# A change to a kernel

A Trainium2 kernel in raw Bass for eight cores. Each change is traced through the code before it is run; then its result is given, and at the end why.

## The inputs

From the reference program:

~~~python
kernel_name = 'mk_sandwich_d1_jaxref_2048_f7ac39'
def setup_inputs(seed: int = 0):
    np.random.seed(seed)
    _w = jnp.asarray
    def _L0_attn_setup():
        import jax, jax.numpy as jnp
        import numpy as np
        D_MODEL = 2048
        NUM_HEADS = 16
        DILATION = 2
        SEG = 512
        HEAD_DIM = D_MODEL // NUM_HEADS
        def _dilated_attention(x):
            B, N, D = x.shape
            w, r, H, hd = (SEG, DILATION, NUM_HEADS, HEAD_DIM)
            pad = -N % w
            x = jnp.pad(x, ((0, 0), (0, pad), (0, 0)))
            Np = N + pad
            nseg = Np // w
            s = w // r
            xs = x.reshape(B, nseg, w, H, hd).transpose(0, 1, 3, 2, 4)
            offsets = jnp.arange(H) % r
            idx = offsets[:, None] + jnp.arange(s)[None, :] * r
            g = jnp.take_along_axis(xs, idx[None, None, :, :, None], axis=3)
            scale = jnp.asarray(hd, x.dtype) ** (-0.5)
            scores = jnp.einsum('bnhqd,bnhkd->bnhqk', g, g) * scale
            attn = jax.nn.softmax(scores, axis=-1)
            out = jnp.einsum('bnhqk,bnhkd->bnhqd', attn, g)
            out_full = jnp.zeros((B, nseg, H, w, hd), dtype=x.dtype)
            out_full = out_full.at[:, :, jnp.arange(H)[:, None], idx, :].set(out)
            out_full = out_full.transpose(0, 1, 3, 2, 4).reshape(B, Np, D)
            return out_full[:, :N, :]
        key = jax.random.key(seed)
        x = jax.random.normal(key, (4, 8192, D_MODEL), dtype=jnp.float32)
        return {'x': x}
    _L0_attn_in = _L0_attn_setup()
    def _L0_ffn_setup():
        import jax, jax.numpy as jnp
        import numpy as np
        TOP_K = 2
        key = jax.random.key(seed)
        ks = jax.random.split(key, 6)
        B, S, H, F, E = (1, 2048, 2048, 1408, 8)
        Fs = 2 * F
        std = jnp.float32(0.02)
        return {'hidden_states': jax.random.normal(ks[0], (B, S, H), jnp.float32), 'gate_weight': jax.random.normal(ks[1], (E, H), jnp.float32) * std, 'gate_up_weights': jax.random.normal(ks[2], (E, 2 * F, H), jnp.float32) * std, 'down_weights': jax.random.normal(ks[3], (E, H, F), jnp.float32) * std, 'shared_gate_up': jax.random.normal(ks[4], (2 * Fs, H), jnp.float32) * std, 'shared_down': jax.random.normal(ks[5], (H, Fs), jnp.float32) * std}
    _L0_ffn_in = _L0_ffn_setup()
    _d = {
        "L0_attn_x": _L0_attn_in["x"],
        "L0_ffn_gate_weight": _L0_ffn_in["gate_weight"],
        "L0_ffn_gate_up_weights": _L0_ffn_in["gate_up_weights"],
        "L0_ffn_down_weights": _L0_ffn_in["down_weights"],
        "L0_ffn_shared_gate_up": _L0_ffn_in["shared_gate_up"],
        "L0_ffn_shared_down": _L0_ffn_in["shared_down"],
    }
    _x0 = _d["L0_attn_x"]
    _d["L0_attn_x"] = jax.random.normal(jax.random.fold_in(jax.random.key(seed), 1), (16, 2048, 2048), dtype=_x0.dtype)
    del _x0
    return _d
~~~

## The kernel

This version passes the check below. Parts that the changes do not touch are left out, as marked.

~~~python
import numpy as np
import ml_dtypes
from contextlib import ExitStack
import concourse.bass as bass
import concourse.mybir as mybir
# ... lines 6 to 11 stand in the diff
AX = mybir.AxisListType
D = 2048
T = 4096
TB = 256
NG = T // TB
HC = 16
NHG = 8
F = 1408
NF = 11
NE = 8
NR = 2 * T // TB + NE - 1
NB = 2 * NG + NR
R0 = NG
S0 = NG + NR
EPS = 1e-5
SCL = 128.0 ** -0.5
OOB = float(1 << 20)
VP = 130
C_W8, C_KB, C_JB, C_PC = 0, 16, 32, 72
C_N = C_PC + NF
def build_program():
    nc = bass.Bass("TRN2", target_bir_lowering=False)
    x_in = nc.dram_tensor("x", [T, D], F32, kind="ExternalInput").ap()
    wgu_in = nc.dram_tensor("wgu_in", [NE * NF * 128, 4096], F32, kind="ExternalInput").ap()
    wdn_in = nc.dram_tensor("wdn_in", [NE * 4 * 128, NF * 512], F32, kind="ExternalInput").ap()
    sgu_in = nc.dram_tensor("sgu_in", [2 * NF * 128, 4096], F32, kind="ExternalInput").ap()
    sdn_in = nc.dram_tensor("sdn_in", [2 * 4 * 128, NF * 512], F32, kind="ExternalInput").ap()
# ... lines 39 to 56 stand in the diff
        return nc.alloc_sbuf_tensor_at(name, [128, cols], dt, offset=at), at
    wgu = [sb(f"wgu{i}", 4096, BF16)[0] for i in range(NF)]
    wdn = [sb(f"wdn{i}", NF * 512, BF16)[0] for i in range(4)]
    xT, _ = sb("xT", HC * TB, BF16)
    act, _ = sb("act", NF * TB, BF16)
# ... lines 62 to 68 stand in the diff
        xb.append(a)
        xb_at.append(at)
    pex, pts = [], []
    for i in range(2):
        a, at = sb(f"pex{i}", 512, BF16)
        pex.append(a)
        if i == 0:
            tab_at = at
# ... lines 77 to 89 left out
    fy, fr1, fr2, fx1 = [], [], [], []
    for i, at in enumerate((slot0, slot1)):
        fy.append(sb(f"fy{i}", D, F32, at)[0])
        fr1.append(sb(f"fra{i}", D, F32, at + 8192)[0])
# ... lines 94 to 110 stand in the diff
    ln2, _ = sb("ln2", 16, F32)
    ln3, _ = sb("ln3", 8, F32)
    nmx, _ = sb("nmx", 16, F32)
    lg, _ = sb("lg", 16, F32)
    ex, _ = sb("ex", 16, F32)
    ra, _ = sb("ra", 16, F32)
    rb, _ = sb("rb", 16, F32)
    rc, _ = sb("rc", 16, F32)
    m1, _ = sb("m1", 16, F32)
    m2, _ = sb("m2", 16, F32)
    msk, _ = sb("msk", 16, BF16)
    rsm, _ = sb("rsm", 16, F32)
    cnt, _ = sb("cnt", 8, F32)
# ... lines 124 to 130 stand in the diff
        return bass.AP(t, off, [[t.shape[1], 128]] + [list(d) for d in dims])
    def drm(t, off, dims):
        return bass.AP(t.tensor, off, [list(d) for d in dims])
    IDN = cmat[:, 0:128]
    UPP = cmat[:, 128:256]
    ONE = cmat[:, 256:384]
    with ExitStack() as ctx:
        En = ctx.enter_context
        ps = [En(nc.psum_tensor(f"ps{i}", [128, 512], F32)) for i in range(8)]
        pst = [p[:, :].bitcast(BF16).tensor for p in ps]
        GU = [0, 1]
# ... lines 142 to 153 stand in the diff
        v_own, v_nm, v_av, v_act, v_xn = (sem("v_own"), sem("v_nm"), sem("v_av"),
# ... lines 155 to 169 stand in the diff
        d_xn2 = [sem(f"d_xn2s{i}") for i in range(2)]
        d_xts = sem("d_xts")
        d_ys = [sem(f"d_ys{i}") for i in range(3)]
        d_fl = [sem(f"d_fl{i}") for i in range(2)]
        d_xtl = sem("d_xtl")
        d_out = [sem(f"d_out{i}") for i in range(2)]
        def w_loads(B):
            return 1 if B < R0 else (B - R0 + 2 if B < S0 else NR + 2)
        block = En(nc.Block(no_gpsimd_drain=True))
        @block.tensor
        def _(t):
            def attn_transposes(g, tt):
                t.wait_ge(v_xn, g + 1)
                bank = (TPB, SB[0])[tt]
                if g > 0:
                    t.wait_ge(a_xt, 4 * (g - 2) + 1 + tt if g >= 2 else 0)
# ... lines 186 to 189 left out
            def scores(k, h):
                t.wait_ge(a_nt, 2 * (k + 1))
                if h == 1 and k >= 2:
                    t.wait_ge(v_lg, k - 1)
                if h == 2 and k >= 2:
                    t.wait_ge(a_xt, 4 * (k - 1))
                if h >= 3:
                    t.wait_ge(a_exp, 8 * k + h - 2)
                bank = ps[SB[h % 3]]
# ... lines 199 to 203 left out
            def prob_transposes(k, h):
                t.wait_ge(a_exp, 8 * k + h + 1)
# ... lines 206 to 213 left out
            def attn_out(k, h):
# ... lines 215 to 217 left out
                else:
                    t.wait_ge(v_av, 8 * k + h - 1)
                bank = ps[DN[h % 2]]
# ... lines 221 to 227 left out
            def gate_up(B, i):
# ... lines 229 to 231 left out
                if i == 0:
                    if B < S0:
                        t.wait_ge(a_xt, 4 * (B + 1))
                    else:
                        t.wait_ge(d_xtl, 16 * (B - S0 + 1))
                bank = ps[GU[n % 2]]
# ... lines 238 to 244 left out
            def down(B, i):
# ... lines 246 to 248 left out
                if n >= 2:
                    if n - 2 < 8 * S0:
                        t.wait_ge(a_dn, n - 1)
                    else:
                        t.wait_ge(v_ya, n - 1 - 8 * S0)
                if B + 2 < NG and i < 2:
                    t.wait_ge(v_av, 8 * (B + 2) + 7 + i)
                if i == 0:
                    t.wait_ge(v_act, NF * B + NF - 1)
                bank = ps[DN[n % 2]]
# ... lines 259 to 266 left out
            def block_transposes(j, b):
                k = j + 1
                tt, half = divmod(b, 2)
                if j < R0:
                    t.wait_ge(v_xn2, 2 * j + tt + 1)
                else:
                    t.wait_ge(d_xr[j % 2], 32 * ((j - R0) // 2 + 1))
                if b == 0:
                    t.wait_ge(a_xt, 4 * j)
                    t.wait_ge(a_pt, 8 * min(k + 1, NG))
                    t.wait_ge(a_nt, 2 * min(k + 1, NG))
# ... lines 278 to 284 stand in the diff
                                              tt * D + half * 1024 + h * 128 + 128], IDN)
                i.then_inc(p_xt, 1)
            def gate(g):
                t.wait_ge(a_xt, 4 * (g + 1))
                for tt in range(2):
                    for hc in range(HC):
                        i = t.matmul(ps[SB[1]][:, tt * 8: tt * 8 + 8],
# ... lines 292 to 295 left out
            def ranks(g):
                t.wait_ge(v_msk, g + 1)
                t.wait_ge(a_xt, 4 * (g + 1))
                bank = ps[SB[2]]
                t.matmul(bank[:, 0:8], UPP, msk[:, 0:8], start=True, stop=True)
                t.matmul(bank[:, 8:16], UPP, msk[:, 8:16], start=True, stop=False)
                t.matmul(bank[:, 8:16], ONE, msk[:, 0:8], start=False, stop=True)
# ... lines 303 to 308 stand in the diff
            attn_transposes(0, 1)
            for k in range(NB + 2):
                B = k - 2
                for i in range(NF):
                    if k < NG and i < 8:
                        scores(k, i)
                    if k < NG and 2 <= i < 10:
                        prob_transposes(k, i - 2)
                    if k < NG and i >= 3:
# ... lines 318 to 323 stand in the diff
                    if 1 <= i <= 4 and 1 <= k <= S0:
                        block_transposes(k - 1, i - 1)
                    if i in (5, 6) and k + 1 < NG:
# ... lines 327 to 332 stand in the diff
        def _(s):
            def silu_part(B, i):
                n = NF * B + i
                s.wait_ge(p_gu, n + 1)
                s.wait_ge(v_act, max(0, n - 1))
                src = ps[GU[n % 2]][:, 0:256]
                if B < R0:
# ... lines 340 to 342 left out
            def attn_evict(g, tt):
                bank = (TPB, SB[0])[tt]
                s.wait_ge(p_nt, 2 * g + tt + 1)
                s.activation(apx(xnT, tt * 128, [[256, 8], [1, 128]]),
                             apx(pst[bank], 0, [[128, 8], [1, 128]]), AF.Copy).then_inc(a_nt, 1)
            def prob_evict(k, h):
                s.wait_ge(p_pt, 8 * k + h + 1)
                s.wait_ge(p_av, max(0, 8 * k + h - 1))
                s.activation(pts[h % 2][:, :], apx(pst[TPB], 0, [[1, 512]]),
                             AF.Copy).then_inc(a_pt, 1)
            def exps(k, h):
# ... lines 354 to 360 left out
                i.then_inc(a_exp, 1)
            def down_evict(B, i):
# ... lines 363 to 366 left out
                s.activation(ys[q % 3][:, (i % 2) * 512: (i % 2) * 512 + 512],
                             ps[DN[n % 2]][:, :], AF.Copy).then_inc(a_dn, 1)
            def block_evict(j, b):
                tt, half = divmod(b, 2)
                s.wait_ge(p_xt, 4 * j + b + 1)
                if b == 0 and j >= 1:
# ... lines 373 to 379 stand in the diff
                    a = yat[k % 2][:, tt * 1024:(tt + 1) * 1024]
                    s.activation(a, a, AF.Identity, bias=ln2[:, 14 + tt: 15 + tt],
# ... lines 382 to 388 stand in the diff
                s.wait_ge(v_ln4, n + 1)
                s.activation(fr1[tt][:, :], fx1[tt][:, :], AF.Identity,
                             bias=ln3[:, 6 + tt: 7 + tt]).then_inc(a_res, 1)
# ... lines 392 to 423 left out
        def _(v):
            own = [0]
            def mark(i):
                i.then_inc(v_own, 1)
                own[0] += 1
            def settle():
                v.wait_ge(v_own, own[0])
# ... lines 431 to 443 left out
            def row_max(k, h):
                o = 4 * (h % 3)
                v.wait_ge(p_sc, 8 * k + h + 1)
                mark(v.tensor_reduce(nmx[:, o: o + 2],
                                     apx(ps[SB[h % 3]], 0, [[256, 2], [1, 256]]),
                                     axis=AX.X, op=ALU.max, negate=True))
                settle()
                v.tensor_scalar(nmx[:, o + 2: o + 4], nmx[:, o: o + 2], SCL, None,
                                op0=ALU.mult).then_inc(v_nm, 1)
            def act_part(B, i):
                n = NF * B + i
                bank = ps[GU[n % 2]]
                v.wait_ge(a_sil, n + 1)
                if B < R0:
# ... lines 458 to 461 left out
                    v.scalar_tensor_tensor(act[:, i * 256:(i + 1) * 256], sga[:, :], 0.5,
                                           bank[:, 256:512], op0=ALU.mult,
                                           op1=ALU.mult).then_inc(v_act, 1)
                else:
                    v.tensor_tensor(act[:, i * 256:(i + 1) * 256], sil[n % 2][:, :],
                                    bank[:, 256:512], op=ALU.mult).then_inc(v_act, 1)
            def attn_evict(k, h):
                bank = ps[DN[h % 2]]
                v.wait_ge(p_av, 8 * k + h + 1)
                if h == 0 and k >= 2:
                    v.wait_ge(d_xn2[k % 2], 32 * (k // 2))
# ... lines 473 to 476 left out
                v.tensor_tensor(apx(yat[k % 2], h * 128, [[1024, 2], [1, 128]]),
                                apx(bank, 0, [[129, 2], [1, 128]]),
                                apx(nmx, 12 + 2 * (h % 2), [[1, 2], [0, 128]]),
                                op=ALU.mult).then_inc(v_av, 1)
# ... lines 481 to 498 left out
            def attn_tail(k):
                y, x = yat[k % 2], xb[k % 2]
                own_half, other = (k % 2) * 1024, (1 - k % 2) * 1024
                v.wait_ge(v_av, 8 * k + 8)
# ... lines 503 to 521 left out
            def attn_tail2(k):
# ... lines 523 to 527 left out
                for tt in range(2):
                    a = x[:, tt * D + own_half: tt * D + own_half + 1024]
                    v.wait_ge(a_yn, 2 * k + tt + 1)
                    v.tensor_tensor(a, y[:, tt * 1024:(tt + 1) * 1024], a,
                                    op=ALU.add).then_inc(v_x1, 1)
# ... lines 533 to 540 left out
                mark(v.tensor_scalar(rsm[:, 12:14], apx(ln3, 1, [[2, 2]]), EPS, None, op0=ALU.add))
                inv_sqrt(ln3[:, 4:6], 2)
                for tt in range(2):
                    v.tensor_scalar(xr[k % 2][:, tt * D:(tt + 1) * D], x[:, tt * D:(tt + 1) * D],
                                    ln3[:, 2 * tt: 2 * tt + 1], ln3[:, 4 + tt: 5 + tt],
                                    op0=ALU.subtract, op1=ALU.mult).then_inc(v_xn2, 1)
            W8 = apx(cst, C_W8, [[8, 2], [1, 8]])
            def two(buf):
                return apx(buf, 0, [[8, 2], [1, 8]])
            def per_tile(buf, o):
# ... lines 551 to 557 stand in the diff
                    v.wait_ge(v_lg, g + 1)
                    mark(v.tensor_reduce(rsm[:, 0:2], two(lg), axis=AX.X, op=ALU.max))
                    settle()
                    v.wait_ge(a_rex, g)
                    v.tensor_tensor(two(ra), two(lg), per_tile(rsm, 0),
                                    op=ALU.subtract).then_inc(v_rd, 1)
                if n == 1:
                    v.wait_ge(v_rd, g + 1)
                    mark(v.scalar_tensor_tensor(two(rb), two(ra), 0.0, W8,
                                                op0=ALU.is_ge, op1=ALU.mult))
# ... lines 568 to 586 left out
                if n == 5:
# ... lines 588 to 591 left out
                    v.tensor_tensor(msk[:, :], m1[:, :], m2[:, :], op=ALU.add).then_inc(v_msk, 1)
            def route_place(g):
                v.wait_ge(a_rex, g + 1)
                bank = ps[SB[2]]
# ... lines 596 to 600 left out
                for c in range(2):
                    mark(v.tensor_scalar(eid[:, 32 * c + 2 * g: 32 * c + 2 * g + 2],
                                         rsm[:, 2 + 4 * c: 4 + 4 * c], -1.0, 8.0,
                                         op0=ALU.mult, op1=ALU.add))
                settle()
                mark(v.tensor_tensor(cmb[:, 32 + 2 * g: 34 + 2 * g], rsm[:, 10:12],
                                     cmb[:, 2 * g: 2 * g + 2], op=ALU.mult))
                v.wait_ge(p_rank, g + 1)
                mark(v.tensor_tensor(two(rc), apx(bank, 0, [[8, 2], [1, 8]]),
                                     apx(cnt, 0, [[0, 2], [1, 8]]), op=ALU.add))
                settle()
                v.tensor_tensor(cnt[:, :], cnt[:, :], bank[:, 16:24],
                                op=ALU.add).then_inc(v_rk, 1)
# ... lines 614 to 633 stand in the diff
                return apx(tbe, n * 40, [[1, NR], [0, NE]])
            def exv(n):
                return apx(tbe, n * 40, [[0, NR], [1, NE]])
            def blocks_table():
                v.wait_ge(v_rk, NG)
                A3 = apx(tmpa, 0, [[NE, NR], [1, NE]])
                B3 = apx(tmpb, 0, [[NE, NR], [1, NE]])
                mark(v.tensor_tensor(apx(tmpc, 0, [[16, NE], [1, 16]]),
                                     apx(cnt, 0, [[1, NE], [0, 16]]),
                                     apx(cst, C_KB, [[0, NE], [1, 16]]), op=ALU.is_gt))
                settle()
                mark(v.tensor_reduce(tb(0, 8), apx(tmpc, 0, [[16, NE], [1, 16]]),
                                     axis=AX.X, op=ALU.add))
# ... lines 647 to 684 left out
                i.then_inc(v_wix, 1)
                mark(v.tensor_tensor(B3, A3, apx(cnt, 0, [[0, NR], [1, NE]]), op=ALU.mult))
                mark(v.tensor_tensor(tb(9), cst[:, C_JB: C_JB + NR], tb(6), op=ALU.subtract))
                settle()
                mark(v.tensor_reduce(tb(10), B3, axis=AX.X, op=ALU.add))
                mark(v.tensor_scalar(tb(9), tb(9), float(TB), None, op0=ALU.mult))
                settle()
                mark(v.tensor_tensor(tb(10), tb(10), tb(9), op=ALU.subtract))
                mark(v.scalar_tensor_tensor(tb(9), tb(3), float(T), tb(9),
# ... lines 694 to 709 stand in the diff
                                     apx(cst, C_JB, [[0, 64], [1, NE]]), op=ALU.is_equal))
# ... lines 711 to 728 stand in the diff
                n = 8 * B + i
                a = fy[tt][:, h4 * 512:(h4 + 1) * 512]
                settle()
                v.wait_ge(p_dn, n + 1)
                v.tensor_tensor(a, a, ps[DN[n % 2]][:, :], op=ALU.add).then_inc(v_ya, 1)
                v.wait_ge(v_ya, n + 1 - 8 * S0)
                mark(v.bn_stats(st1[:, i * 6:(i + 1) * 6], a))
            def last_stats(g, tt):
                settle()
                mark(v.bn_aggr(ln3[:, 2 * tt: 2 * tt + 2], st1[:, tt * 24:(tt + 1) * 24]))
                settle()
                mark(v.tensor_scalar(rsm[:, 12:13], ln3[:, 2 * tt + 1: 2 * tt + 2], EPS, None,
                                     op0=ALU.add))
                inv_sqrt(ln3[:, 4 + tt: 5 + tt], 1)
# ... lines 743 to 753 stand in the diff
            for c in range(8):
                ln1_stats(0, c)
            ln1_apply(0)
            for k in range(NB + 2):
                B = k - 2
                for i in range(NF + 1):
# ... lines 760 to 766 left out
                        ln1_stats(k + 1, i - 3)
                    if 2 <= k < NG + 1:
                        if 1 <= i <= 6:
# ... lines 770 to 791 stand in the diff
                    ln1_apply(k + 1)
                if k < NG:
                    attn_tail2(k)
                if 1 <= k <= NG:
                    logits(k - 1)
                if B >= S0:
                    for i in range(8):
# ... lines 799 to 813 stand in the diff
                for tt in range(2):
                    g.dma_start(xb[n % 2][:, tt * D:(tt + 1) * D],
                                x_in[n * TB + tt * 128: n * TB + tt * 128 + 128, :]
                                ).then_inc(d_x[n % 2], 16)
# ... lines 818 to 830 left out
            def load_routed(j, i):
                r = j - R0
                ix = bass.IndirectOffsetOnAxis(wix[:, r * 15 + i: r * 15 + i + 1], 0)
                if i < NF:
                    g.indirect_dma_start(wgu[i][:, :], None, wgu_in[:, :], ix,
                                         bounds_check=top_gu,
                                         oob_is_err=False).then_inc(d_w[i], 16)
                else:
# ... lines 839 to 870 stand in the diff
                if n >= 2:
                    g.wait_ge(v_out, n - 1)
                for c in range(2):
                    g.indirect_dma_start(
                        (fr1, fr2)[c][tt][:, :], None, yr_d[:, :],
                        bass.IndirectOffsetOnAxis(rpo[:, 32 * c + n: 32 * c + n + 1], 0),
                        bounds_check=top_yr, oob_is_err=False).then_inc(d_fr[tt], 16)
            load_x(0)
            g.dma_start(gts[:, :], gate_in[:, :]).then_inc(d_gts, 16)
# ... lines 880 to 906 stand in the diff
                slab_free(S0 - 1, i)
                load_shared(1, i)
            g.wait_ge(v_rpo, 1)
            n_half = 4 * S0
# ... lines 911 to 915 left out
        def _(y):
# ... lines 917 to 926 left out
            def store_xt(g):
                y.wait_ge(a_xt, 4 * (g + 1))
# ... lines 929 to 934 left out
            def load_last(n):
                tt = n % 2
                if n >= 2:
                    y.wait_ge(v_out, n - 1)
                    y.wait_ge(d_out[tt], 16 * (n // 2))
                y.dma_start(fy[tt][:, :], ysh_d[n * 128:(n + 1) * 128, :]).then_inc(d_fl[tt], 16)
                y.dma_start(fx1[tt][:, :], x1_d[n * 128:(n + 1) * 128, :]).then_inc(d_fl[tt], 16)
            def load_xt(g):
                y.wait_ge(p_gu, NF * (S0 + g))
                y.dma_start(xT[:, :], xt_d[g * 128:(g + 1) * 128, :]).then_inc(d_xtl, 16)
            def store_out(n):
                tt = n % 2
                y.wait_ge(v_out, n + 1)
                y.dma_start(out[n * 128:(n + 1) * 128, :], fy[tt][:, :]).then_inc(d_out[tt], 16)
            y.dma_start(cmat[:, :], cmat_in[:, :]).then_inc(d_cst, 16)
            y.dma_start(cst[:, :], cst_in[:, :]).then_inc(d_cst, 16)
            y.dma_start(tok[:, :], tok_in[:, :]).then_inc(d_cst, 16)
            for k in range(S0 + 2):
# ... lines 953 to 960 left out
                if k < NG:
                    store_rows(k, x1_d, xb[k % 2], v_x1, d_x1[k % 2])
                if B >= 0 and k < S0 + 1:
# ... lines 964 to 969 stand in the diff
            n_half = 4 * R0
            y.wait_ge(d_ys[0], 16 * len(range(0, n_half, 3)))
            y.wait_ge(d_ys[1], 16 * len(range(1, n_half, 3)))
            y.wait_ge(d_ys[2], 16 * len(range(2, n_half, 3)))
            y.wait_ge(a_xt, 4 * S0)
            load_xt(0)
            store_half(S0 - 1, 3)
            load_last(0)
            n_half = 4 * S0
# ... lines 979 to 996 left out
def _rows():
    seg = np.concatenate([np.arange(0, 512, 2), np.arange(1, 512, 2)])
    return np.concatenate([s * 512 + seg for s in range(T // 512)])
def _constants():
    cmat = np.zeros((128, 384), np.float32)
    cmat[:, 0:128] = np.eye(128)
    cmat[:, 128:256] = np.triu(np.ones((128, 128)), 1)
    cmat[:, 256:384] = 1.0
    p = np.arange(128)[:, None]
    cst = np.zeros((128, C_N), np.float32)
    cst[:, C_W8:C_W8 + 16] = np.tile(8 - np.arange(8), 2)
# ... lines 1008 to 1015 stand in the diff
    return np.ascontiguousarray(w.transpose(0, 2, 5, 4, 1, 3)).reshape(n * NF * 128, 4096)
def _down_slabs(w, cols):
    n = w.shape[0]
    w = w[:, cols, :].reshape(n, 4, 512, NF, 128)
    return np.ascontiguousarray(w.transpose(0, 1, 4, 3, 2)).reshape(n * 4 * 128, NF * 512)
def kernel(L0_attn_x, L0_ffn_gate_weight, L0_ffn_gate_up_weights,
           L0_ffn_down_weights, L0_ffn_shared_gate_up, L0_ffn_shared_down):
    cols, rows = _columns(), _rows()
    x = np.asarray(L0_attn_x, dtype=np.float32)
    wgu = _gate_up_slabs(np.asarray(L0_ffn_gate_up_weights, dtype=np.float32), cols)
    wdn = _down_slabs(np.asarray(L0_ffn_down_weights, dtype=np.float32), cols)
    sg = np.asarray(L0_ffn_shared_gate_up, dtype=np.float32)
    sg = sg.reshape(2, 2, F, D).transpose(1, 0, 2, 3).reshape(2, 2 * F, D)
    sgu = _gate_up_slabs(sg, cols)
    sd = np.asarray(L0_ffn_shared_down, dtype=np.float32)
# ... lines 1031 to 1044 stand in the diff
        oc = np.asarray(res.results[c]["out"])
        inv = np.empty((T, D), dtype=np.float32)
        inv[np.ix_(rows, cols)] = oc
        outs.append(inv.reshape(2, 2048, D))
    return np.concatenate(outs, axis=0)
~~~

## The check

Each version is built for the chip and then run in the instruction-level simulator with its race detector on. The run must end, and the outputs must be finite and agree with the reference within bounds. A version can fail by a data race, a semaphore race, a deadlock, NaN or inf, wrong values, a read of memory that it has not written, or a refusal by the build. The simulator fills memory that was never written with NaN and refuses most reads of bytes that still belong to an earlier tile. The race detector takes semaphore waits and drains, with what follows from them, as order. Queue order serves between TensorE's matmuls and transposes, except in the row-tile case below; on another engine it does not order a compute instruction's write after an earlier compute instruction's read, whatever the distance. It also counts as data races, when nothing orders them, two engines on one PSUM bank and 32-partition quadrant, reads included; two matmuls from different row tiles of one tiling mode into one bank and quadrant; and two Pool instructions in which different Q7 cores both read or both write the same 16 partitions, the cores being counted from each operand's start partition. A wait on an engine's compute instruction covers its earlier compute instructions. Most reads of SBUF or PSUM bytes last written under another tensor's name are refused, padding included.

## Change 1, to the kernel above

~~~diff
--- before.py
+++ after.py
@@ -6,6 +6,7 @@
 from concourse.bass_utils import run_bass_kernel_spmd
 F32 = mybir.dt.float32
 BF16 = mybir.dt.bfloat16
+F16 = mybir.dt.float16
 I32 = mybir.dt.int32
 AF = mybir.ActivationFunctionType
 ALU = mybir.AluOpType
@@ -39,18 +40,18 @@
     gate_in = nc.dram_tensor("gate_in", [128, HC * NE], F32, kind="ExternalInput").ap()
     cmat_in = nc.dram_tensor("cmat_in", [128, 384], BF16, kind="ExternalInput").ap()
     cst_in = nc.dram_tensor("cst_in", [128, C_N], F32, kind="ExternalInput").ap()
-    tok_in = nc.dram_tensor("tok_in", [128, T // 128], I32, kind="ExternalInput").ap()
+    tok_in = nc.dram_tensor("tok_in", [128, T // 128], F32, kind="ExternalInput").ap()
+    iota_in = nc.dram_tensor("iota_in", [128, 256], BF16, kind="ExternalInput").ap()
     out = nc.dram_tensor("out", [T, D], F32, kind="ExternalOutput").ap()
     x1_d = nc.dram_tensor("x1_d", [T, D], BF16, kind="Internal").ap()
     xn2_d = nc.dram_tensor("xn2_d", [T, D], BF16, kind="Internal").ap()
     xt_d = nc.dram_tensor("xt_d", [NG * 128, HC * TB], BF16, kind="Internal").ap()
     ysh_d = nc.dram_tensor("ysh_d", [T, D], F32, kind="Internal").ap()
     yr_d = nc.dram_tensor("yr_d", [NR * TB, D], F32, kind="Internal").ap()
-    slot_d = nc.dram_tensor("slot_d", [NE * T, 1], I32, kind="Internal").ap()
     base = (nc.sbuf_base + 63) // 64 * 64
     place = [base]
     def sb(name, cols, dt, at=None):
-        size = cols * (2 if dt == BF16 else 4)
+        size = cols * (2 if dt in (BF16, F16) else 4)
         if at is None:
             at = place[0]
             place[0] = at + (size + 31) // 32 * 32
@@ -62,7 +63,7 @@
     sil = [sb(f"sil{i}", TB, F32)[0] for i in range(2)]
     sga, sga_at = sb("sga", TB, F32)
     xn, slot0 = sb("xn", 2 * NHG * VP, BF16)
-    xnT, _ = sb("xnT", NHG * TB, BF16)
+    xnT, xnT_at = sb("xnT", NHG * TB, BF16)
     xb, xb_at = [], []
     for i in range(2):
         a, at = sb(f"xb{i}", 2 * D, BF16)
@@ -94,17 +95,25 @@
         fx1.append(sb(f"fx{i}", D, BF16, at + 16384)[0])
         fr2.append(sb(f"frb{i}", D, F32, at + 20480)[0])
     wix, _ = sb("wix", NR * 15, I32, tab_at)
-    gix, _ = sb("gix", NR * 2, I32, tab_at + 2368)
-    tix = [sb(f"tix{i}", 2, I32, tab_at + 2688 + 32 * i)[0] for i in range(2)]
+    tix, _ = sb("tix", NR * 2, I32, tab_at + 2368)
     tmpa, _ = sb("tmpa", NR * NE, F32, xb_at[0])
     tmpb, _ = sb("tmpb", NR * NE, F32, xb_at[0] + 1280)
     tmpc, _ = sb("tmpc", 64 * NE, F32, xb_at[0] + 2560)
-    tmpd, _ = sb("tmpd", 64, F32, xb_at[0] + 4608)
+    tmpd, _ = sb("tmpd", 80, F32, xb_at[0] + 4608)
+    tmpe, _ = sb("tmpe", 80, F32, xb_at[0] + 7040)
     tbe, _ = sb("tbe", 12 * 40, F32, xb_at[0] + 5120)
+    ohl = [sb(f"ohl{i}", 4 * 128, F16, xnT_at + 1024 * i)[0] for i in range(4)]
+    ohh = [sb(f"ohh{i}", 4 * 256, F16, xb_at[1] + 2048 * i)[0] for i in range(4)]
+    iot, _ = sb("iot", 256, BF16, slot0)
+    lst, _ = sb("lst", 256, F16, slot0 + 512)
+    sel, _ = sb("sel", 2 * 2 * NR, F16, slot0 + 1024)
+    qix, _ = sb("qix", 64, I32, slot0 + 1344)
+    lo, _ = sb("lo", 64, F32, slot0 + 1600)
+    hi, _ = sb("hi", 64, F32, slot0 + 1856)
     cmat, _ = sb("cmat", 384, BF16)
     gts, _ = sb("gts", HC * NE, BF16)
     cst, _ = sb("cst", C_N, F32)
-    tok, _ = sb("tok", T // 128, I32)
+    tok, _ = sb("tok", T // 128, F32)
     st1, _ = sb("st1", 48, F32)
     st2, _ = sb("st2", 24, F32)
     ln1, _ = sb("ln1", 8, F32)
@@ -124,7 +133,6 @@
     eid, _ = sb("eid", 64, F32)
     rnk, _ = sb("rnk", 64, F32)
     cmb, _ = sb("cmb", 64, F32)
-    six, _ = sb("six", 8, I32)
     rpo, _ = sb("rpo", 64, I32, sga_at)
     assert place[0] <= nc.sbuf_usable_end, (place[0], nc.sbuf_usable_end)
     def apx(t, off, dims):
@@ -142,12 +150,14 @@
         SB = [2, 3, 4]
         TPB = 5
         DN = [6, 7]
-        XBK = [5, 2, 3, 4]
+        def xbk(j):
+            return [5, 2, 3, 4] if j < NG - 1 else [5, 4, 3, 4]
         def sem(n):
             return En(nc.semaphore(n))
         p_nt, p_sc, p_pt, p_av = sem("p_nt"), sem("p_sc"), sem("p_pt"), sem("p_av")
         p_gu, p_dn, p_xt, p_gate, p_rank = (sem("p_gu"), sem("p_dn"), sem("p_xt"),
                                             sem("p_gate"), sem("p_rank"))
+        p_oh, p_tix = sem("p_oh"), sem("p_tix")
         a_nt, a_exp, a_pt, a_sil = sem("a_nt"), sem("a_exp"), sem("a_pt"), sem("a_sil")
         a_dn, a_xt, a_yn, a_rex, a_res = (sem("a_dn"), sem("a_xt"), sem("a_yn"),
                                           sem("a_rex"), sem("a_res"))
@@ -155,15 +165,14 @@
                                           sem("v_act"), sem("v_xn"))
         v_ln2, v_x1, v_xn2, v_lg, v_rd = (sem("v_ln2"), sem("v_x1"), sem("v_xn2"),
                                           sem("v_lg"), sem("v_rd"))
-        v_msk, v_rk, v_six, v_wix, v_gix, v_rpo = (sem("v_msk"), sem("v_rk"), sem("v_six"),
-                                                   sem("v_wix"), sem("v_gix"), sem("v_rpo"))
+        v_msk, v_rk, v_plc, v_wix, v_rpo = (sem("v_msk"), sem("v_rk"), sem("v_plc"),
+                                            sem("v_wix"), sem("v_rpo"))
+        v_oh, v_lst, v_tix = sem("v_oh"), sem("v_lst"), sem("v_tix")
         v_ya, v_ln4, v_out = sem("v_ya"), sem("v_ln4"), sem("v_out")
-        q_tix = sem("q_tix")
         d_cst, d_gts = sem("d_cst"), sem("d_gts")
         d_x = [sem(f"d_x{i}") for i in range(2)]
         d_w = [sem(f"d_w{i}") for i in range(15)]
-        d_six = [sem(f"d_six{i}") for i in range(2)]
-        d_tix = [sem(f"d_tix{i}") for i in range(2)]
+        d_iot = sem("d_iot")
         d_xr = [sem(f"d_xr{i}") for i in range(2)]
         d_fr = [sem(f"d_fr{i}") for i in range(2)]
         d_x1 = [sem(f"d_x1s{i}") for i in range(2)]
@@ -278,7 +287,9 @@
                     t.wait_ge(a_exp, 8 * min(k + 1, NG))
                     t.wait_ge(v_lg, max(0, min(k - 1, NG)))
                     t.wait_ge(v_rk, max(0, min(k - 1, NG)))
-                bank = XBK[b]
+                if b == 3 and j >= NG - 1:
+                    t.wait_ge(a_xt, 4 * j + 2)
+                bank = xbk(j)[b]
                 for h in range(8):
                     i = t.transpose(apx(pst[bank], h * 128, [[1, 128]]),
                                     xr[j % 2][:, tt * D + half * 1024 + h * 128:
@@ -303,6 +314,26 @@
                 t.matmul(bank[:, 16:24], ONE, msk[:, 0:8], start=True, stop=False)
                 i = t.matmul(bank[:, 16:24], ONE, msk[:, 8:16], start=False, stop=True)
                 i.then_inc(p_rank, 1)
+            def lists(g):
+                t.wait_ge(v_oh, g + 1)
+                if g == 0:
+                    t.wait_ge(a_exp, 8 * NG)
+                    t.wait_ge(a_nt, 2 * NG)
+                bank = ps[SB[0]]
+                for u in range(4):
+                    for h in range(2):
+                        i = t.matmul(bank[:, h * 128:(h + 1) * 128],
+                                     ohh[g % 4][:, u * 256 + h * 128: u * 256 + h * 128 + 128],
+                                     ohl[g % 4][:, u * 128:(u + 1) * 128],
+                                     start=(g == 0 and u + h == 0),
+                                     stop=(g == NG - 1 and u + h == 4))
+                i.then_inc(p_oh, 1)
+            def tokens_of_blocks():
+                t.wait_ge(v_lst, 2)
+                for h in range(2):
+                    i = t.matmul(ps[SB[0]][:, 256: 256 + 2 * NR], lst[:, h * 128:(h + 1) * 128],
+                                 sel[:, h * 2 * NR:(h + 1) * 2 * NR], start=(h == 0), stop=(h == 1))
+                i.then_inc(p_tix, 1)
             t.wait_ge(d_cst, 48)
             t.wait_ge(d_gts, 16)
             attn_transposes(0, 0)
@@ -318,6 +349,12 @@
                         attn_out(k, i - 3)
                     if 2 <= k < NG + 2 and i == (8 if k < NG + 1 else 2):
                         ranks(k - 2)
+                    if k == NG and i >= 1:
+                        lists(i - 1)
+                    if k == NG + 1 and i == 4:
+                        lists(NG - 1)
+                    if k == NG + 1 and i == 6:
+                        tokens_of_blocks()
                     if B >= 0:
                         gate_up(B, i)
                 for i in range(8):
@@ -327,6 +364,8 @@
                         attn_transposes(k + 1, i - 5)
                     if i == 6 and 1 <= k <= NG:
                         gate(k - 1)
+                    if k == NG and i <= 4:
+                        lists(10 + i)
                     if B >= 0:
                         down(B, i)
         @block.scalar
@@ -373,7 +412,7 @@
                     s.wait_ge(d_xts, 16 * min(j, NG))
                     s.wait_ge(p_gate, min(j, NG))
                 s.activation(apx(xT, half * 8 * 256 + tt * 128, [[256, 8], [1, 128]]),
-                             apx(pst[XBK[b]], 0, [[128, 8], [1, 128]]), AF.Copy).then_inc(a_xt, 1)
+                             apx(pst[xbk(j)[b]], 0, [[128, 8], [1, 128]]), AF.Copy).then_inc(a_xt, 1)
             def attn_norm(k):
                 s.wait_ge(v_ln2, k + 1)
                 for tt in range(2):
@@ -382,7 +421,7 @@
                                  scale=ln2[:, 12 + tt: 13 + tt]).then_inc(a_yn, 1)
             def route_exp(g):
                 s.wait_ge(v_rd, g + 1)
-                s.wait_ge(v_six, g)
+                s.wait_ge(v_plc, g)
                 s.activation(ex[:, :], ra[:, :], AF.Exp).then_inc(a_rex, 1)
             def residual(g, tt):
                 n = 2 * g + tt
@@ -551,7 +590,7 @@
                 return apx(buf, o, [[1, 2], [0, 8]])
             def logits(g):
                 v.wait_ge(p_gate, g + 1)
-                v.wait_ge(v_six, g)
+                v.wait_ge(v_plc, g)
                 v.tensor_copy(lg[:, :], ps[SB[1]][:, 0:16]).then_inc(v_lg, 1)
             def route(g, n):
                 if n == 0:
@@ -614,20 +653,38 @@
                 for c, m in enumerate((m1, m2)):
                     mark(v.tensor_tensor(two(rb), two(m), two(rc), op=ALU.mult))
                     settle()
-                    mark(v.tensor_reduce(rnk[:, 32 * c + 2 * g: 32 * c + 2 * g + 2], two(rb),
-                                         axis=AX.X, op=ALU.add))
-                    settle()
-                if g >= 2:
-                    v.wait_ge(d_six[g % 2], 64 * (g // 2))
-                for c in range(2):
-                    o = 32 * c + 2 * g
-                    i = v.scalar_tensor_tensor(six[:, 4 * (g % 2) + 2 * c: 4 * (g % 2) + 2 * c + 2],
-                                               eid[:, o: o + 2], float(T), rnk[:, o: o + 2],
-                                               op0=ALU.mult, op1=ALU.add)
+                    i = v.tensor_reduce(rnk[:, 32 * c + 2 * g: 32 * c + 2 * g + 2], two(rb),
+                                        axis=AX.X, op=ALU.add)
                     if c == 0:
                         mark(i)
-                settle()
-                i.then_inc(v_six, 1)
+                        settle()
+                i.then_inc(v_plc, 1)
+            def split_ranks(g, n):
+                def cols(buf):
+                    return apx(buf, 2 * g, [[32, 2], [1, 2 * n]])
+                v.wait_ge(v_plc, g + n)
+                mark(v.tensor_scalar(cols(qix), cols(rnk), 1.0 / 128, -63.5 / 128,
+                                     op0=ALU.mult, op1=ALU.add))
+                settle()
+                mark(v.scalar_tensor_tensor(cols(lo), cols(qix), -128.0, cols(rnk),
+                                            op0=ALU.mult, op1=ALU.add))
+                mark(v.scalar_tensor_tensor(cols(hi), cols(eid), 32.0, cols(qix),
+                                            op0=ALU.mult, op1=ALU.add))
+                settle()
+            def one_hots(g):
+                if g >= 4:
+                    v.wait_ge(p_oh, g - 3)
+                for u in range(4):
+                    n = 32 * (u // 2) + 2 * g + u % 2
+                    mark(v.tensor_scalar(ohl[g % 4][:, u * 128:(u + 1) * 128], iot[:, 0:128],
+                                         lo[:, n: n + 1], tok[:, 2 * g + u % 2: 2 * g + u % 2 + 1],
+                                         op0=ALU.is_equal, op1=ALU.mult))
+                    i = v.tensor_scalar(ohh[g % 4][:, u * 256:(u + 1) * 256], iot[:, :],
+                                        hi[:, n: n + 1], None, op0=ALU.is_equal)
+                    if u < 3:
+                        mark(i)
+                settle()
+                i.then_inc(v_oh, 1)
             def tb(n, w=NR):
                 return tbe[:, n * 40: n * 40 + w]
             def blk(n):
@@ -694,16 +751,28 @@
                                             op0=ALU.mult, op1=ALU.add))
                 settle()
                 for tt in range(2):
-                    mark(v.tensor_scalar(tb(11), tb(10), cst[:, C_PC + tt: C_PC + tt + 1], OOB,
+                    mark(v.tensor_scalar(apx(tmpd, tt, [[2, NR]]), tb(9), 1.0 / 128, float(tt),
+                                         op0=ALU.mult, op1=ALU.add))
+                for tt in range(2):
+                    mark(v.tensor_scalar(apx(tmpe, tt, [[2, NR]]), tb(10),
+                                         cst[:, C_PC + tt: C_PC + tt + 1], OOB,
                                          op0=ALU.is_le, op1=ALU.mult))
-                    settle()
-                    i = v.scalar_tensor_tensor(apx(gix, tt, [[2, NR]]), tb(9),
-                                               cst[:, C_PC + tt: C_PC + tt + 1], tb(11),
-                                               op0=ALU.add, op1=ALU.add)
-                    if tt == 0:
+                settle()
+                for h in range(2):
+                    i = v.tensor_scalar(sel[:, h * 2 * NR:(h + 1) * 2 * NR], tmpd[:, 0: 2 * NR],
+                                        cst[:, C_PC + h: C_PC + h + 1], None, op0=ALU.is_equal)
+                    if h == 0:
                         mark(i)
-                        settle()
-                i.then_inc(v_gix, 1)
+                settle()
+                i.then_inc(v_lst, 1)
+            def lists_out():
+                v.wait_ge(p_oh, NG)
+                v.tensor_copy(lst[:, :], ps[SB[0]][:, 0:256]).then_inc(v_lst, 1)
+            def tokens_out():
+                v.wait_ge(p_tix, 1)
+                v.scalar_tensor_tensor(tix[:, :], ps[SB[0]][:, 256: 256 + 2 * NR], float(T // 2),
+                                       tmpe[:, 0: 2 * NR], op0=ALU.add,
+                                       op1=ALU.add).then_inc(v_tix, 1)
             def rows_of_tokens():
                 C3 = apx(tmpc, 0, [[NE, 64], [1, NE]])
                 mark(v.tensor_tensor(C3, apx(eid, 0, [[1, 64], [0, NE]]),
@@ -711,18 +780,20 @@
                 settle()
                 mark(v.tensor_tensor(C3, C3, apx(tbe, 2 * 40, [[0, 64], [1, NE]]), op=ALU.mult))
                 settle()
-                mark(v.tensor_reduce(tmpd[:, :], C3, axis=AX.X, op=ALU.add))
-                settle()
-                v.scalar_tensor_tensor(rpo[:, :], tmpd[:, :], float(TB), rnk[:, :],
+                mark(v.tensor_reduce(tmpd[:, 0:64], C3, axis=AX.X, op=ALU.add))
+                settle()
+                v.scalar_tensor_tensor(rpo[:, :], tmpd[:, 0:64], float(TB), rnk[:, :],
                                        op0=ALU.mult, op1=ALU.add).then_inc(v_rpo, 1)
-            def routed_sum(g, tt, c):
+            def routed_sum(g, tt, c, q):
                 n = 2 * g + tt
-                if c == 0:
+                if c == 0 and q == 0:
                     v.wait_ge(d_fl[tt], 32 * (g + 1))
                     v.wait_ge(d_fr[tt], 32 * (g + 1))
-                settle()
-                mark(v.scalar_tensor_tensor(fy[tt][:, :], (fr1, fr2)[c][tt][:, :],
-                                            cmb[:, 32 * c + n: 32 * c + n + 1], fy[tt][:, :],
+                if q == 0:
+                    settle()
+                a = slice(q * 512, (q + 1) * 512)
+                mark(v.scalar_tensor_tensor(fy[tt][:, a], (fr1, fr2)[c][tt][:, a],
+                                            cmb[:, 32 * c + n: 32 * c + n + 1], fy[tt][:, a],
                                             op0=ALU.mult, op1=ALU.add))
             def shared_sum(B, i):
                 tt, h4 = divmod(i, 4)
@@ -743,11 +814,17 @@
                 v.scalar_tensor_tensor(ln3[:, 6 + tt: 7 + tt], ln3[:, 2 * tt: 2 * tt + 1], -1.0,
                                        ln3[:, 4 + tt: 5 + tt], op0=ALU.mult,
                                        op1=ALU.mult).then_inc(v_ln4, 1)
-            def last_sum(g, tt):
-                v.wait_ge(a_res, 2 * g + tt + 1)
-                v.scalar_tensor_tensor(fy[tt][:, :], fy[tt][:, :], ln3[:, 4 + tt: 5 + tt],
-                                       fr1[tt][:, :], op0=ALU.mult,
-                                       op1=ALU.add).then_inc(v_out, 1)
+            def last_sum(g, tt, q):
+                if q == 0:
+                    v.wait_ge(a_res, 2 * g + tt + 1)
+                a = slice(q * 512, (q + 1) * 512)
+                i = v.scalar_tensor_tensor(fy[tt][:, a], fy[tt][:, a], ln3[:, 4 + tt: 5 + tt],
+                                           fr1[tt][:, a], op0=ALU.mult, op1=ALU.add)
+                if q < 3:
+                    mark(i)
+                else:
+                    settle()
+                    i.then_inc(v_out, 1)
             mark(v.memset(cnt[:, :], 0.0))
             mark(v.memset(apx(xn, 128, [[VP, 2 * NHG], [1, 2]]), 1.0))
             v.wait_ge(d_cst, 48)
@@ -770,22 +847,37 @@
                             route(k - 2, i - 1)
                         if i == 9:
                             route_place(k - 2)
+                    if k == NG:
+                        if i == 0:
+                            v.wait_ge(d_iot, 16)
+                            split_ranks(0, NG - 2)
+                        if i <= 10:
+                            one_hots(i)
                     if k == NG + 1:
                         if i == 0:
                             for n in range(6):
                                 route(k - 2, n)
                         if i == 2:
                             route_place(k - 2)
+                            split_ranks(NG - 1, 1)
+                            one_hots(NG - 1)
                             blocks_table()
+                        if i == 5:
+                            lists_out()
+                        if i == 7:
+                            tokens_out()
                     if k == NG + 2 and i == 4:
                         rows_of_tokens()
-                    if B >= S0:
-                        if i in (2, 4):
-                            routed_sum(B - S0, 0, (i - 2) // 2)
-                        if i in (6, 8):
-                            routed_sum(B - S0, 1, (i - 6) // 2)
-                    if B >= S0 + 1 and i == 1:
-                        last_sum(B - 1 - S0, 1)
+                    if B >= S0 + 1 and i in (1, 2):
+                        last_sum(B - 1 - S0, 1, 2 * i - 2)
+                        last_sum(B - 1 - S0, 1, 2 * i - 1)
+                    if B >= S0 and i >= 2:
+                        for n in range((i - 2) * 16 // 10, (i - 1) * 16 // 10):
+                            routed_sum(B - S0, n // 8, n // 4 % 2, n % 4)
+                if k == NG:
+                    split_ranks(NG - 2, 1)
+                    for g in range(11, NG - 1):
+                        one_hots(g)
                 if k < NG:
                     attn_tail(k)
                 if k + 1 < NG:
@@ -799,15 +891,16 @@
                         shared_sum(B, i)
                         if i == 3:
                             last_stats(B - S0, 0)
-                        if i == 5:
-                            last_sum(B - S0, 0)
+                        if i >= 5:
+                            last_sum(B - S0, 0, i - 5)
                     last_stats(B - S0, 1)
-            last_sum(NG - 1, 1)
+                    last_sum(B - S0, 0, 3)
+            for q in range(4):
+                last_sum(NG - 1, 1, q)
         @block.gpsimd
         def _(g):
             top_gu = g.to_reg(NE * NF * 128 - 1)
             top_dn = g.to_reg(NE * 4 * 128 - 1)
-            top_slot = g.to_reg(NE * T - 1)
             top_tok = g.to_reg(T - 1)
             top_yr = g.to_reg(NR * TB - 1)
             def load_x(n):
@@ -839,32 +932,13 @@
                     g.indirect_dma_start(wdn[i - NF][:, :], None, wdn_in[:, :], ix,
                                          bounds_check=top_dn,
                                          oob_is_err=False).then_inc(d_w[i], 16)
-            def scatter_slots(n):
-                g.wait_ge(v_six, n + 1)
-                for c in range(2):
-                    for tt in range(2):
-                        o = 4 * (n % 2) + 2 * c + tt
-                        g.indirect_dma_start(
-                            slot_d[:, :], bass.IndirectOffsetOnAxis(six[:, o: o + 1], 0),
-                            tok[:, 2 * n + tt: 2 * n + tt + 1], None,
-                            bounds_check=top_slot, oob_is_err=False).then_inc(d_six[n % 2], 16)
-            def fetch_tokens(j):
-                r = j - R0
-                if r >= 2:
-                    g.wait_ge(d_xr[j % 2], 32 * (r // 2))
-                for tt in range(2):
-                    g.indirect_dma_start(
-                        tix[j % 2][:, tt: tt + 1], None, slot_d[:, :],
-                        bass.IndirectOffsetOnAxis(gix[:, 2 * r + tt: 2 * r + tt + 1], 0),
-                        bounds_check=top_slot, oob_is_err=False).then_inc(d_tix[j % 2], 16)
             def fetch_rows(j):
                 r = j - R0
-                g.wait_ge(d_tix[j % 2], 32 * (r // 2 + 1))
                 g.wait_ge(p_xt, 4 * (j - 1))
                 for tt in range(2):
                     g.indirect_dma_start(
                         xr[j % 2][:, tt * D:(tt + 1) * D], None, xn2_d[:, :],
-                        bass.IndirectOffsetOnAxis(tix[j % 2][:, tt: tt + 1], 0),
+                        bass.IndirectOffsetOnAxis(tix[:, 2 * r + tt: 2 * r + tt + 1], 0),
                         bounds_check=top_tok, oob_is_err=False).then_inc(d_xr[j % 2], 16)
             def fetch_results(n):
                 tt = n % 2
@@ -880,27 +954,19 @@
             load_x(1)
             for i in range(15):
                 load_shared(0, i)
-            for k in range(NG + 2):
-                if k >= 2:
-                    scatter_slots(k - 2)
-                if k + 2 < NG:
-                    g.wait_ge(d_x1[k % 2], 32 * (k // 2 + 1))
-                    g.wait_ge(v_xn2, 2 * k + 2)
-                    load_x(k + 2)
-            for p in range(2):
-                g.wait_ge(d_six[p], 64 * (NG // 2))
-                g.wait_ge(d_xn2[p], 32 * (NG // 2))
+            for k in range(NG - 2):
+                g.wait_ge(d_x1[k % 2], 32 * (k // 2 + 1))
+                g.wait_ge(v_xn2, 2 * k + 2)
+                load_x(k + 2)
             g.wait_ge(v_wix, 1)
-            g.wait_ge(v_gix, 1)
-            g.memset(tix[0][:, :], 0).then_inc(q_tix, 1)
-            g.memset(tix[1][:, :], 0).then_inc(q_tix, 1)
-            g.wait_ge(q_tix, 2)
-            fetch_tokens(R0)
             for j in range(R0, S0):
-                if j + 1 < S0:
-                    fetch_tokens(j + 1)
-                fetch_rows(j)
                 for i in range(15):
+                    if i == (3 if j == R0 else 0):
+                        if j == R0:
+                            g.wait_ge(v_tix, 1)
+                            for p in range(2):
+                                g.wait_ge(d_xn2[p], 32 * (NG // 2))
+                        fetch_rows(j)
                     slab_free(j - 1, i)
                     load_routed(j, i)
             for i in range(15):
@@ -964,6 +1030,11 @@
                     store_half(B, 3)
                 if k < NG:
                     store_rows(k, xn2_d, xr[k % 2], v_xn2, d_xn2[k % 2])
+                if k == NG - 1:
+                    y.wait_ge(d_x1[0], 32 * (NG // 2))
+                    y.wait_ge(d_x1[1], 32 * (NG // 2))
+                    y.wait_ge(v_av, 8 * NG)
+                    y.dma_start(iot[:, :], iota_in[:, :]).then_inc(d_iot, 16)
             y.wait_ge(v_rpo, 1)
             y.wait_ge(d_x1[0], 32 * (NG // 2))
             y.wait_ge(d_x1[1], 32 * (NG // 2))
@@ -1008,8 +1079,9 @@
     cst[:, C_KB:C_KB + 16] = TB * np.arange(16)
     cst[:, C_JB:C_JB + NR] = np.arange(NR)
     cst[:, C_PC:C_PC + NF] = p + 128 * np.arange(NF)
-    tok = (p + 128 * np.arange(T // 128)).astype(np.int32)
-    return cmat.astype(ml_dtypes.bfloat16), cst, tok
+    tok = (p + 128 * np.arange(T // 128) - T // 2).astype(np.float32)
+    iota = np.tile(np.arange(256), (128, 1)).astype(ml_dtypes.bfloat16)
+    return cmat.astype(ml_dtypes.bfloat16), cst, tok, iota
 def _gate_up_slabs(w, cols):
     n = w.shape[0]
     w = w[:, :, cols].reshape(n, 2, NF, 128, HC, 128)
@@ -1031,14 +1103,14 @@
     sdn = _down_slabs(sd.reshape(D, 2, F).transpose(1, 0, 2), cols)
     gt = np.asarray(L0_ffn_gate_weight, dtype=np.float32)[:, cols]
     gt = np.ascontiguousarray(gt.reshape(NE, HC, 128).transpose(2, 1, 0)).reshape(128, HC * NE)
-    cmat, cst, tok = _constants()
+    cmat, cst, tok, iota = _constants()
     nc = build_program()
     in_maps = []
     for c in range(8):
         xc = x[2 * c:2 * c + 2].reshape(T, D)[rows][:, cols]
         in_maps.append({"x": np.ascontiguousarray(xc), "wgu_in": wgu, "wdn_in": wdn,
                         "sgu_in": sgu, "sdn_in": sdn, "gate_in": gt, "cmat_in": cmat,
-                        "cst_in": cst, "tok_in": tok})
+                        "cst_in": cst, "tok_in": tok, "iota_in": iota})
     res = run_bass_kernel_spmd(nc, in_maps, core_ids=list(range(8)))
     outs = []
     for c in range(8):
~~~

### Trace

1. Hunks in order.
- F16 is added and `sb` sizes it at 2 bytes. `tok` becomes F32; `iota_in` is new and `slot_d` is gone.
- `tix` takes the place of `gix`. `ohl`, `ohh`, `iot`, `lst`, `sel`, `qix`, `lo`, `hi` and `tmpe` overlay xn, xnT and xb; `six` is gone.
- `xbk` moves block 1 from bank 2 to bank 4 for j >= 15, with a wait at b == 3.
- New semaphores: p_oh, p_tix, v_oh, v_lst, v_tix, v_plc, d_iot.
- TensorE gains `lists` and `tokens_of_blocks` in bank 2.
- VectorE gains `split_ranks`, `one_hots`, `lists_out` and `tokens_out`. `routed_sum` and `last_sum` are cut in quarters.
- Pool loses the scatter and token fetch, and `fetch_rows` reads `tix`. Sync loads `iot`. The host makes `iota` and shifts `tok` by -2048.

2. Overlay bytes. xn has 2*8*130*2 = 4160 bytes, and the last overlay, hi, ends at 1856+256 = 2112. ohl is 4*1024 = 4096, exactly xnT. ohh is 4*2048 = 8192, exactly xb1. In xb0: tmpc 2560..4608, tmpd 4608..4928, tbe 5120..7040, tmpe 7040..7360, under 8192. tix is 78*4 = 312 bytes at the old gix place. Nothing collides, and the allocated total does not grow.

3. Are the old owners finished? Sync at k = 15 stores x1 and xn2 rows, then waits d_x1 on both parities at 256 and `y.wait_ge(v_av, 8 * NG)`, then loads `iot`. v_av 128 follows the last p_av, hence all TensorE reads of xn and xnT by scores and attn_out. VectorE waits `d_iot` 16 before `split_ranks`. attn_tail2(15) also reads xb1 on VectorE, and queue order does not protect a write after that read. `store_rows(k, xn2_d, ..., v_xn2, ...)` precedes the iot load on Sync; its body is not printed, but it is handed v_xn2 to wait on, and d_iot then carries the order. tix lies over pex/pts; p_tix follows every earlier TensorE read on that queue.

4. Indices. `qix` is (rnk-63.5)/128 written as I32: rnk 127 gives 0.496, rnk 128 gives 0.504, so it is the floor only if conversion rounds to nearest. Truncation would leave lo = 128 for rank 128 and lose that token. The Trainium skill does not say how the store rounds. The -63.5 bias is built for rounding to nearest, so this remains a small risk. hi = 32*eid+q is at most 255, exact in bf16 iota; lo is below 128.

5. Values. `ohl` holds tok in -2048..2047, exact in fp16. lo and tok are both fp32 pointer scalars, so of the same dtype, as the VectorE page requires of two such operands. The matmul gives out[hi mod 128, h*128+lo]. The second matmul contracts hi: lhsT = lst half, rhs = sel, out[lo, 2r+tt]. sel compares tb(9)/128+tt with p+128h, where tb(9) = expert*4096 + block start. `tokens_out` adds 2048 and tmpe, with one PSUM and one SBUF tensor: legal. Rows past the count get 2^20 and are skipped; xr rows then keep earlier finite values under the same tensor name, and their results are not gathered.

6. Flags in bank 2. `start=(g == 0 and u + h == 0)` clears the whole bank once. The first h = 1 matmul finds clear bits in columns 128..255 and overwrites; everything later accumulates. As the PSUM page has it, one first flag per shared bank serves groups on disjoint columns. u+h == 4 occurs only at u = 3, h = 1. tokens_of_blocks clears again, but after v_lst 2, when lst has been copied. Columns 256..333 fit 512.

7. Bank 2 owners at lists(0): exps by a_exp 128, attention transposes by a_nt 32, block j = 14 b = 1 by gate(14)'s wait a_xt 60 at k = 15. From j = 15, `xbk` avoids bank 2. Bank 4: block 15 waits v_rk 15 at b == 0, after route_place(14)'s last read; block 16 waits v_rk 16; b = 3 waits a_xt 4*j+2, the eviction of b = 1. ranks(15) waits a_xt 64. ScalarE's order around that eviction is not printed; nothing shown makes it wait on later TensorE work.

8. Can lists and one_hots lock? k = 16: VectorE i = 0 does split_ranks(0,14), v_plc 14, already placed at k = 15. one_hots(i) precedes TensorE lists(i) at i+1. one_hots(4) wants p_oh 1, lists(0) at TensorE i = 1; one_hots(10) wants 7, lists(6) at i = 7. route_place(14) at VectorE i = 9 wants ranks(14) at TensorE i = 8, which needs v_msk from i = 6. After the loop one_hots(14) wants p_oh 11, from lists(10) at down index 0, not behind any later one_hots. k = 17: ranks(15) at i = 2, one_hots(15), lists(15) at i = 4, lists_out at i = 5, tokens at TensorE i = 6, tokens_out at i = 7. Progress holds throughout.

9. The settle lost from route_place: its last reduce of rb is unmarked, and the next `route` overwrites rb. `logits(g)` has `v.wait_ge(v_plc, g)` on VectorE before it, which closes this; for g = 15, split_ranks waits v_plc 16, so rnk is also ready for rows_of_tokens. tmpd is rewritten at k = 18 after p_tix, which implies v_lst 2 and the sel reads.

10. Pool. j = 16 loads slabs 0..2, then waits v_tix 1 and d_xn2 256, then fetch_rows(16) with p_xt 60. v_tix needs no routed slab, as block 15 uses shared weights. For j > 16 the fetch comes first, as before. tix is written once, so dropping the d_tix waits leaves no reuse.

11. Quarter sums. Pieces i = 2..11 cover n = 0..15; c = 1, q = 0 settles after all c = 0 quarters. last_sum(g,0) takes q 0..2 at i = 5..7 and q 3 after last_stats(g,1), which writes ln3 2, 3, 5, 7, not column 4. v_out sits on the last quarter, and a wait on it covers earlier ones. last_sum(.,1) ends at i = 2 before routed_sum of that turn, so load_last's v_out wait is met.

12. Release to the final tiles: fy, fr and fx loads wait v_rpo, which follows p_tix and p_oh on VectorE, so lst, sel and ohh are no longer read.

13. Weighing: no fault is established. The riskiest new access is the one-hot write over xnT and xb1, closed by `v.wait_ge(d_iot, 16)` behind Sync's waits. Residual doubts are integer rounding and the unprinted ScalarE order. The forecast is a pass.

Verdict before the run: it passes the check (chance of passing: 81 in 100).

### Result

The version passed the check. It also gave the right result on a Trainium2 chip.

## Why change 1 passed

A near version failed with a data race:

~~~text
RaceCondition: Single-core race (core 0)
WRITE(ys0_71) without proper synchronization with prior op READ(iot_102) which is DVE instruction #2496, but this WRITE is only synchronized with DVE instructions through #2480.
Prior Instruction I-49809 : DVE TensorScalarPtr out=[dt.float16@ohh2_100_set+768:[[1024, 128], [1, 256]]] in=[dt.bfloat16@iot_102_set:[[256, 128], [1, 256]], dt.float32@hi_107_set+61:[[64, 128], [1, 1]]] op0=AluOpType.is_equal reverse0=False op1=AluOpType.bypass reverse1=False apply_transpose=False is_tensor_scalar_addr=False is_scalar_tensor_tensor=False is_tensor_tensor_scan=False negate_second_output=False  update:S[v_oh]++1
[cut]
~~~

From that version to this one:

~~~diff
--- before.py
+++ after.py
@@ -64,5 +64,5 @@
     sga, sga_at = sb("sga", TB, F32)
     xn, slot0 = sb("xn", 2 * NHG * VP, BF16)
-    xnT, _ = sb("xnT", NHG * TB, BF16)
+    xnT, xnT_at = sb("xnT", NHG * TB, BF16)
     xb, xb_at = [], []
     for i in range(2):
@@ -103,12 +103,12 @@
     tmpe, _ = sb("tmpe", 80, F32, xb_at[0] + 7040)
     tbe, _ = sb("tbe", 12 * 40, F32, xb_at[0] + 5120)
-    ohl = [sb(f"ohl{i}", 4 * 128, F16, xb_at[1] + 1024 * i)[0] for i in range(4)]
-    ohh = [sb(f"ohh{i}", 4 * 256, F16, xb_at[1] + 4096 + 2048 * i)[0] for i in range(4)]
-    iot, _ = sb("iot", 256, BF16, xb_at[1] + 12288)
-    lst, _ = sb("lst", 256, F16, xb_at[1] + 12800)
-    sel, _ = sb("sel", 2 * 2 * NR, F16, xb_at[1] + 13312)
-    qix, _ = sb("qix", 64, I32, xb_at[1] + 13632)
-    lo, _ = sb("lo", 64, F32, xb_at[1] + 13888)
-    hi, _ = sb("hi", 64, F32, xb_at[1] + 14144)
+    ohl = [sb(f"ohl{i}", 4 * 128, F16, xnT_at + 1024 * i)[0] for i in range(4)]
+    ohh = [sb(f"ohh{i}", 4 * 256, F16, xb_at[1] + 2048 * i)[0] for i in range(4)]
+    iot, _ = sb("iot", 256, BF16, slot0)
+    lst, _ = sb("lst", 256, F16, slot0 + 512)
+    sel, _ = sb("sel", 2 * 2 * NR, F16, slot0 + 1024)
+    qix, _ = sb("qix", 64, I32, slot0 + 1344)
+    lo, _ = sb("lo", 64, F32, slot0 + 1600)
+    hi, _ = sb("hi", 64, F32, slot0 + 1856)
     cmat, _ = sb("cmat", 384, BF16)
     gts, _ = sb("gts", HC * NE, BF16)
@@ -1034,4 +1034,5 @@
                     y.wait_ge(d_x1[0], 32 * (NG // 2))
                     y.wait_ge(d_x1[1], 32 * (NG // 2))
+                    y.wait_ge(v_av, 8 * NG)
                     y.dma_start(iot[:, :], iota_in[:, :]).then_inc(d_iot, 16)
             y.wait_ge(v_rpo, 1)
~~~

The riskiest part is laying the list buffers over storage whose owner has finished. The near version put `iot` at `xb_at[1] + 12288`, while `xb1` is 2·2048·2 = 8192 bytes, so `iot`, `lst`, `sel`, `qix`, `lo` and `hi` all lay past its end. The message names what lay there: WRITE(ys0) against READ(iot). Its `hi` column 61 is 32 + 2·14 + 1, so the reader is the last instruction of `one_hots(14)`. The writer is cut off; likely it is `down_evict`, whose `ys[q % 3]` stays in use through the blocks below `S0`. By the message the write is ordered only behind DVE instruction #2480, so no wait of it reaches the end of `one_hots(14)`.

Here `ohh` fills `xb1` exactly (4·2048 = 8192), `ohl` fills `xnT` (4096), and the six small buffers end at 2112 of xn's 4160 bytes. Those owners finish with attention. Sync waits `d_x1` and `y.wait_ge(v_av, 8 * NG)` before loading `iot`, and VectorE waits `v.wait_ge(d_iot, 16)` before `split_ranks`. A version with the new layout but without the `v_av` wait is not run.

The deciding rule comes from the check and the message: a write on one engine and an access by another to the same SBUF bytes need an order between them, here a semaphore wait, whatever the tensors' names.

The trace in hindsight. Steps 2 and 3 decided it: byte extents inside dead buffers, then the waits that end the old owners' use. Step 3 rests on the unprinted body of `store_rows` for attn_tail2's reads of `xb1`, and step 7 leaves the ScalarE order open. Step 5's remark that rows past the count are not gathered rests partly on left-out lines. The passing simulator run settles step 7's deadlock doubt for the check, and step 4's rounding doubt for these inputs; the right result on the chip settles the rounding there too. The trace did not ask which buffers beside these stay live, which is where the near version failed.

To carry over. When new buffers are laid over old ones at hand-computed offsets, add offset and size against the old buffer's byte size, and find the wait that follows its last reader and writer. An offset past the end can land on a buffer still written each block.
